# A change to a kernel

A Trainium2 kernel in raw Bass. Each change is traced through the code before it is run; then its result is given, and at the end why.

## The inputs

The reference program's inputs, by name, type and shape:

~~~text
x: float32 [6250, 256]
src: int32 [100000]
dst: int32 [100000]
L0_gnn_W: float32 [4, 64, 256]
L0_gnn_att: float32 [4, 128]
L0_mix_Wqkv: float32 [256, 768]
L0_mix_Wout: float32 [256, 256]
L0_mix_gamma: float32 [256]
L0_ffn_W_gat: float32 [256, 16]
L0_ffn_att_src: float32 [4, 4]
L0_ffn_att_dst: float32 [4, 4]
L0_ffn_b_gat: float32 [16]
L0_ffn_ln_gamma: float32 [16]
L0_ffn_ln_beta: float32 [16]
L0_ffn_W1: float32 [4, 256, 512]
L0_ffn_b1: float32 [4, 512]
L0_ffn_W2: float32 [4, 512, 256]
L0_ffn_b2: float32 [4, 256]
L0_ffn_edge_index: int32 [2, 131072]
~~~

## The kernel

This version passes the check below. Parts that the changes do not touch are left out, as marked.

~~~python
from contextlib import ExitStack
import concourse.bass as bass
from concourse import mybir
P = 128
N = 6250
NT = (N + P - 1) // P
NPAD = NT * P
LAST = N - (NT - 1) * P
D = 256
H = 4
EPS = 1e-5
NEG = -1.0e30
NOWHERE = 1 << 20
HIS = 64
MIX_HEADS, MIX_DIM = 8, 32
EXPERTS, HIDDEN = 4, 512
FFN_BLOCK = 7
F32 = mybir.dt.float32
BF16 = mybir.dt.bfloat16
FP16 = mybir.dt.float16
I32 = mybir.dt.int32
ALU = mybir.AluOpType
ACT = mybir.ActivationFunctionType
AX = mybir.AxisListType.X
class Graph:
    def __init__(self, name, edges, width, chunk, cols, slope):
        self.name, self.edges, self.width, self.chunk, self.cols, self.slope = name, edges, width, chunk, cols, slope
        self.per_head = cols // H
        self.chunks = width // chunk
        self.row = cols + H
        self.state = cols + 2 * H
        assert width % chunk == 0 and self.chunks % 2 == 0 and P * width >= edges
GNN = Graph("gnn", 100000, 784, 14, 256, 0.01)
FFN = Graph("ffn", 131072, 1024, 16, 16, 0.2)
SORT_BLOCKS = P
SORT_TILES = FFN.width // P
PUT_TILES = 2
def first(i):
    return isinstance(i, int) and i == 0
def in_pairs(eng, count, step):
    for s in range(2):
        step(s, 0, s)
    with eng.Fori(1, count // 2) as i:
        for s in range(2):
# ... lines 45 to 50 stand in the diff
    return ap.unsqueeze(2).to_broadcast([P, H, per_head])
class Kernel:
    def __init__(self, nc, io):
        self.nc, self.io = nc, io
        self.keep = ExitStack()
        self.scratch, self.sems = {}, {}
        self.part = "all"
    def sb(self, stack, name, shape, dt=F32):
        return stack.enter_context(self.nc.sbuf_tensor(f"{self.part}_{name}", list(shape), dt))
    def several(self, stack, name, *shapes):
        sizes = [1] * len(shapes)
        for n, shape in enumerate(shapes):
            for d in shape[1:]:
                sizes[n] *= d
        whole, at, views = self.sb(stack, name, [P, sum(sizes)]), 0, []
        for shape, size in zip(shapes, sizes):
            view = whole[0:shape[0], at:at + size]
            if len(shape) == 3:
                view = view.rearrange("p (a b) -> p a b", b=shape[2])
            elif len(shape) == 4:
                view = view.rearrange("p (a b c) -> p a b c", b=shape[2], c=shape[3])
            views.append(view)
            at += size
        return views
    def ps(self, stack, name, shape, dt=F32):
        return stack.enter_context(self.nc.psum_tensor(f"{self.part}_{name}", list(shape), dt))
    def sem(self, stack, name):
        sem = self.nc.alloc_semaphore(f"{self.part}_{name}")
        if stack not in self.sems:
            self.sems[stack] = []
            stack.callback(self.clear_sems, stack)
        self.sems[stack].append(sem)
        return sem
    def clear_sems(self, stack):
        self.nc.clear_and_free_semaphores(self.sems.pop(stack))
        self.nc.all_engine_barrier()
    def dram(self, name, shape, dt=F32):
        t = self.nc.dram_tensor(name, list(shape), dt, kind="Internal").ap()
        self.scratch[name] = t
        return t
    def setup(self):
        nc, io, keep = self.nc, self.io, self.keep
        self.ident = self.sb(keep, "ident", [P, P])
        self.ones = self.sb(keep, "ones", [P, P])
        self.below = self.sb(keep, "below", [P, P])
        self.ed = {g.name: self.sb(keep, f"ed_{g.name}", [P, NT, H]) for g in (GNN, FFN)}
        self.seg_at = {g.name: self.sb(keep, f"seg_at_{g.name}", [P, NT + 1], I32) for g in (GNN, FFN)}
        self.end_at = {g.name: self.sb(keep, f"end_at_{g.name}", [P, NT + 7], I32) for g in (GNN, FFN)}
        self.carry_at = {g.name: self.sb(keep, f"carry_at_{g.name}", [P, NT + 7], I32) for g in (GNN, FFN)}
        self.base_ffn = self.sb(keep, "base_ffn", [P, HIS])
        self.edge_src = {g.name: self.sb(keep, f"src_{g.name}", [P, g.width + 2 * g.chunk], I32)
                         for g in (GNN, FFN)}
        self.row_dram = {"gnn": self.dram("gnn_rows", [NPAD, GNN.row]), "ffn": self.dram("ffn_rows", [NPAD, FFN.row])}
        self.qkv_dram = self.dram("qkv", [NPAD, 3 * D])
        self.seg_dram = {g.name: self.dram(f"seg_{g.name}", [P * g.width, 1 + H]) for g in (GNN, FFN)}
        self.state_dram = {g.name: self.dram(f"state_{g.name}", [P * g.width, g.state]) for g in (GNN, FFN)}
        self.carry_dram = {g.name: self.dram(f"carry_{g.name}", [P, g.state]) for g in (GNN, FFN)}
        self.lo_dram = self.dram("dst_lo", [P, FFN.width], I32)
# ... lines 109 to 144 left out
    def segments(self, g, dst):
# ... lines 146 to 149 left out
        with ExitStack() as here:
# ... lines 151 to 202 left out
            def _(pe):
                def step(n, i, s):
                    pe.wait_ge(hot, n + 1)
                    for u in range(U):
                        mm = pe.matmul(hist[:, :], oh_lo[:, s, u, :], oh_hi[:, s, u, :],
                                       start=(first(n) and u == 0), stop=False, skip_group_check=True)
                    mm.then_inc(counted, 1)
                in_pairs(pe, groups, step)
# ... lines 211 to 214 left out
            def _(dve):
# ... lines 216 to 227 left out
                def step(n, i, s):
                    if not first(i):
                        dve.wait_ge(counted, n - 1)
                    for out, part, size in ((oh_lo, lo, P), (oh_hi, hi, HIS)):
                        ins = dve.tensor_tensor(out[:, s, :, :], iota[:, 0:size].unsqueeze(1).to_broadcast([P, U, size]),
                                                part[:, bass.ds(n * U, U)].unsqueeze(2).to_broadcast([P, U, size]),
                                                ALU.is_equal)
                    ins.then_inc(hot, 1)
                in_pairs(dve, groups, step)
# ... lines 237 to 288 left out
    def norm_stats(self, stack):
# ... lines 290 to 292 left out
        with ExitStack() as here:
# ... lines 294 to 303 left out
            def _(dve):
                dve.memset(eps[:, :], EPS)
                with dve.Fori(0, NT // 7) as i:
                    for u in range(7):
                        dve.bn_stats(st[:, u, :], self.X[:, bass.ds(i * 7 + u, 1), :].rearrange("p a d -> p (a d)"))
# ... lines 309 to 312 left out
                    dve.tensor_copy(mv[:, bass.ds(i * 7, 7), :], mv7[:, :, :])
# ... lines 314 to 322 left out
    def project(self):
# ... lines 324 to 326 left out
        with ExitStack() as here:
            mean, rstd = self.norm_stats(here)
            w_rows = self.sb(here, "w_rows", [P, 2, D])
            att = self.sb(here, "att", [P, 2, 2 * H])
            wz = self.sb(here, "wz", [P, 2, D + 2 * H])
            wqkv = self.sb(here, "wqkv", [P, 2, 3 * D])
            (xn, xt) = self.several(
                here, "turned_rows",
                [P, 2, D],
                [P, 2, 2, P])
            (z_row, qkv, km) = self.several(
                here, "kmax_parts",
                [P, 2, D + 2 * H],
                [P, 2, 3 * D],
                [P, D])
            kcol = self.sb(here, "kcol", [P, 2])
            kdiag = self.sb(here, "kdiag", [P, 2, P])
            tp = self.ps(here, "tp", [P, 2, 512])
            pz, pqk = self.ps(here, "pz", [P, 2, 512]), self.ps(here, "pqk", [P, 2, 512])
            pv = self.ps(here, "pv", [P, 2, 512])
            names = ("att_clear", "w_loaded", "w_turned", "w_ready", "xn_ready", "turned", "xt_ready", "projected",
                     "z_evac", "qk_evac", "km_ready", "k_turned", "k_diag", "k_spread")
            (att_clear, w_loaded, w_turned, w_ready, xn_ready, turned, xt_ready, projected,
             z_evac, qk_evac, km_ready, k_turned, k_diag, k_spread) = (self.sem(here, n) for n in names)
            z_out = [self.sem(here, f"z_out{s}") for s in range(2)]
            qkv_out = [self.sem(here, f"qkv_out{s}") for s in range(2)]
            block = here.enter_context(nc.Block())
            @block.sync
            def _(sp):
                sp.dma_start(w_rows[:, :, :], io["L0_gnn_W"].rearrange("h o i -> (h o) i").rearrange("(k p) i -> p k i", p=P)) \
                  .then_inc(w_loaded, 16)
                sp.dma_start(wqkv[:, :, :], io["L0_mix_Wqkv"].rearrange("(k p) c -> p k c", p=P)).then_inc(w_loaded, 16)
                sp.wait_ge(att_clear, 1)
                for h in range(H):
                    rows = slice(64 * (h % 2), 64 * (h % 2) + 64)
                    for side in range(2):
                        sp.dma_start(att[rows, h // 2, side * H + h:side * H + h + 1],
                                     io["L0_gnn_att"][h, 64 * side:64 * side + 64].rearrange("(o a) -> o a", a=1)) \
                          .then_inc(w_loaded, 16)
                sp.wait_ge(w_loaded, 160)
                def store(t, i, s):
                    sp.wait_ge(z_evac, t + 1)
                    sp.dma_start(self.row_dram["gnn"][bass.ds(t * P, P), :], z_row[:, s, 0:GNN.row]).then_inc(z_out[s], 16)
                    sp.wait_ge(qk_evac, t + 1)
                    sp.dma_start(self.qkv_dram[bass.ds(t * P, P), :], qkv[:, s, :]).then_inc(qkv_out[s], 16)
                in_pairs(sp, NT, store)
                for s in range(2):
                    sp.wait_ge(z_out[s], 16 * ((NT + 1 - s) // 2))
                    sp.wait_ge(qkv_out[s], 16 * ((NT + 1 - s) // 2))
            @block.tensor
            def _(pe):
                pe.wait_ge(w_loaded, 160)
                for k in range(2):
                    for r in range(2):
                        pe.transpose(pz[:, k, r * P:(r + 1) * P], w_rows[:, r, k * P:(k + 1) * P], ident[:, :])
                for k in range(2):
                    for r in range(2):
                        mm = pe.matmul(pqk[:, k, 0:2 * H], w_rows[:, r, k * P:(k + 1) * P], att[:, r, :],
# ... lines 385 to 397 stand in the diff
                        pe.wait_ge(qk_evac, t - 1)
                    for k in range(2):
                        pe.matmul(pz[:, s, 0:D + 2 * H], xt[:, s, k, :], wz[:, k, :], start=(k == 0), stop=(k == 1))
                    for k in range(2):
                        pe.matmul(pqk[:, s, :], xt[:, s, k, :], wqkv[:, k, 0:2 * D], start=(k == 0), stop=(k == 1))
# ... lines 403 to 409 stand in the diff
                mm.then_inc(k_turned, 1)
                pe.wait_ge(k_diag, 1)
                pe.wait_ge(z_evac, NT)
                for k in range(2):
                    mm = pe.matmul(pz[:, 0, k * P:(k + 1) * P], ones[:, :], kdiag[:, k, :], start=True, stop=True)
                mm.then_inc(k_spread, 1)
            @block.scalar
            def _(act):
                act.wait_ge(w_turned, 1)
                for k in range(2):
# ... lines 420 to 430 stand in the diff
                        act.wait_ge(qkv_out[s], i * 16)
                    act.activation(z_row[:, s, :], pz[:, s, 0:D + 2 * H], ACT.Copy)
# ... lines 433 to 449 stand in the diff
                        dve.wait_ge(qkv_out[s], i * 16)
# ... lines 451 to 457 stand in the diff
                dve.tensor_reduce(kcol[:, :], tp[:, :, 0:P], AX, ALU.max)
                dve.drain()
                for k in range(2):
                    ins = dve.tensor_scalar(kdiag[:, k, :], ident[:, :], kcol[:, k:k + 1], None, ALU.mult)
                ins.then_inc(k_diag, 1)
                dve.wait_ge(k_spread, 1)
                dve.tensor_copy(kmax[:, :], pz[:, 0, 0:D])
    def mix(self, room):
        nc, io = self.nc, self.io
        ident, ones, kmax = self.ident, self.ones, self.kmax
        SCALE = MIX_DIM ** -0.5
        G = 7
        groups = NT // G
        assert groups * G == NT
        out = room.rearrange("p k n -> p (k n)").rearrange("p (t d) -> p t d", d=D)
        with ExitStack() as here:
            (loaded, made, wout, gamma, bmask, ctx, rden, cw, qt, mx, sm, st, mv, mv7, std, eps) = self.several(
                here, "mix_parts",
                [P, 2, G * 2 * D],
                [P, 2, G * D],
                [P, 2, D],
                [P, D],
                [P, P],
                [P, 2, P],
                [P, 2],
                [P, 2, D],
                [P, 2, D],
                [P, 2, G * MIX_HEADS],
                [P, 2, G * MIX_HEADS],
                [P, G, 6],
                [P, NT, 2],
                [P, G, 2],
                [P, NT],
                [P, 1])
            pc = [self.ps(here, f"pc{j}", [P, 512]) for j in range(2)]
            pd = [self.ps(here, f"pd{j}", [P, 512]) for j in range(2)]
            pt, pm = self.ps(here, "pt", [P, 2, 512]), self.ps(here, "pm", [P, 2, 512])
            names = ("w_loaded", "shifted", "k_exp", "summed", "ctx_ready", "cw_made", "cw_ready", "q_shifted", "q_exp",
                     "q_ready", "q_turned", "qt_ready", "mixed", "mix_evac", "var_ready", "std_ready")
            (w_loaded, shifted, k_exp, summed, ctx_ready, cw_made, cw_ready, q_shifted, q_exp,
             q_ready, q_turned, qt_ready, mixed, mix_evac, var_ready, std_ready) = (self.sem(here, n) for n in names)
            kv_in = [self.sem(here, f"kv_in{s}") for s in range(2)]
            q_in = [self.sem(here, f"q_in{s}") for s in range(2)]
            block = here.enter_context(nc.Block())
            def kv(s):
                return loaded[:, s, :].rearrange("p (t d) -> p t d", d=2 * D)
            def tiles(tensor, s):
                return tensor[:, s, :].rearrange("p (t d) -> p t d", d=D)
            def q(s):
                return loaded[:, s, 0:G * D]
            def rows_of(g):
                return bass.ds(g * (G * P), G * P)
            def row(tensor, t):
                return tensor[:, bass.ds(t, 1), :].rearrange("p a d -> p (a d)")
            @block.sync
            def _(sp):
                sp.dma_start(wout[:, :, :], io["L0_mix_Wout"].rearrange("(k p) c -> p k c", p=P)).then_inc(w_loaded, 16)
                sp.dma_start(gamma[:, :], io["L0_mix_gamma"].partition_broadcast(P)).then_inc(w_loaded, 16)
                def load_kv(g, i, s):
                    if not first(i):
# ... lines 518 to 520 left out
                in_pairs(sp, groups, load_kv)
                def load_q(g, i, s):
                    if first(i):
# ... lines 524 to 528 left out
                in_pairs(sp, groups, load_q)
            @block.tensor
            def _(pe):
                def context(g, i, s):
                    pe.wait_ge(k_exp, g + 1)
                    for u in range(G):
                        head = first(g) and u == 0
# ... lines 536 to 544 left out
                in_pairs(pe, groups, context)
# ... lines 546 to 551 left out
                def rows_out(g, i, s):
                    def turn(u):
                        for j in range(2):
                            mm = pe.transpose(pt[:, (s + u) % 2, j * P:(j + 1) * P], tiles(made, s)[:, u, j * P:(j + 1) * P],
                                              ident[:, :])
                        mm.then_inc(q_turned, 1)
                    pe.wait_ge(q_ready, g + 1)
                    turn(0)
                    for u in range(G):
                        t, slot = g * G + u, (s + u) % 2
                        if u < G - 1:
                            turn(u + 1)
                        pe.wait_ge(qt_ready, t + 1)
                        if not (first(g) and u < 2):
# ... lines 566 to 570 left out
                in_pairs(pe, groups, rows_out)
            @block.scalar
            def _(act):
# ... lines 574 to 576 left out
                in_pairs(act, groups, exp_k)
                def copies(g, s):
                    for u in range(G):
                        t, slot = g * G + u, (s + u) % 2
                        act.wait_ge(q_turned, t + 1)
                        if not (first(g) and u < 2):
                            act.wait_ge(mixed, t - 1)
                        act.activation(qt[:, slot, :], pt[:, slot, 0:D], ACT.Copy).then_inc(qt_ready, 1)
                        act.wait_ge(mixed, t + 1)
                        act.activation(row(out, t), pm[:, slot, 0:D], ACT.Copy).then_inc(mix_evac, 1)
                def step(g, i, s):
                    act.wait_ge(q_shifted, g + 1)
                    act.activation(made[:, s, :], made[:, s, :], ACT.Exp).then_inc(q_exp, 1)
                    if not first(g):
                        copies(g - 1, 1 - s)
                in_pairs(act, groups, step)
# ... lines 593 to 596 left out
            def _(dve):
# ... lines 598 to 603 left out
                def shift_k(g, i, s):
                    dve.wait_ge(kv_in[s], i * 16 + 16)
                    if not first(i):
# ... lines 607 to 609 left out
                in_pairs(dve, groups, shift_k)
# ... lines 611 to 624 left out
                def shift_q(g, i, s):
# ... lines 626 to 628 left out
                    if not first(i):
# ... lines 630 to 640 left out
                def stats(g):
# ... lines 642 to 648 left out
                    dve.tensor_copy(mv[:, bass.ds(g * G, G), :], mv7[:, :, :])
                    dve.drain()
                def step(g, i, s):
                    shift_q(g, i, s)
                    if not first(g):
                        normalise_q(g - 1, 1 - s)
                    if not first(i):
                        stats(g - 2)
                in_pairs(dve, groups, step)
# ... lines 658 to 665 left out
                with dve.Fori(0, groups) as g:
                    for u in range(G):
                        t = g * G + u
                        dve.tensor_scalar(row(out, t), row(out, t), mv[:, bass.ds(t, 1), 0], std[:, bass.ds(t, 1)],
                                          ALU.subtract, ALU.mult)
                    dve.drain()
                    block7 = out[:, bass.ds(g * G, G), :]
                    dve.tensor_tensor(block7, block7, gamma[:, :].unsqueeze(1).to_broadcast([P, G, D]), ALU.mult)
                    dve.drain()
                    x7 = self.X[:, bass.ds(g * G, G), :]
                    dve.tensor_tensor(x7, x7, block7, ALU.add)
    def sort_columns(self, stack):
# ... lines 678 to 685 left out
        with ExitStack() as here:
            raw, rawf = self.sb(here, "raw", [P, W], I32), self.sb(here, "rawf", [P, W])
            di, hif = self.sb(here, "di", [P, W], I32), self.sb(here, "hif", [P, W])
            tp = self.ps(here, "tp", [P, 2, 512])
# ... lines 690 to 698 left out
            def _(pe):
                for n in range(2):
                    pe.wait_ge(raw_ready, n + 1)
                    for j in range(T):
                        mm = pe.transpose(tp[:, j // 4, (j % 4) * P:(j % 4 + 1) * P], rawf[:, j * P:(j + 1) * P], ident[:, :])
                    mm.then_inc(raw_turned, 1)
            @block.vector
            def _(dve):
                turned = tp[:, :, :].rearrange(flat)
# ... lines 708 to 732 left out
    def sort_parts(self, stack):
# ... lines 734 to 738 left out
        iota_w, iota_b, iota_p, earlier = self.iota_w, self.iota_b, self.iota_p, self.earlier
# ... lines 740 to 752 left out
        S, Q = T - PUT_TILES, PUT_TILES
# ... lines 754 to 766 left out
        class Steps:
            def sp_load(sp, b, i, s):
                if not first(i):
                    sp.wait_ge(hot, b - 1)
                sp.dma_start(row_d[:, s, :], dst[bass.ds(b * W, W)].partition_broadcast(P)).then_inc(rows_in[s], 16)
                sp.dma_start(row_lo[:, s, :], self.lo_dram[bass.ds(b, 1), :].rearrange("a w -> (a w)")
                             .partition_broadcast(P)).then_inc(rows_in[s], 16)
            def dve_prepare(dve, b, i, s):
                dve.drain()
                dve.wait_ge(rows_in[s], i * 32 + 32)
                if not first(i):
                    dve.wait_ge(looked_up, b * T - T)
                dve.tensor_scalar(oht[:, s, :], row_lo[:, s, :], iota_p[:, 0:1], None, ALU.is_equal)
                for out, part, size in ((oh_lo, lo, P), (oh_hi, hi, HIS)):
                    dve.tensor_tensor(out[:, s, :, :], iota_b[:, 0:size].unsqueeze(1).to_broadcast([P, T, size]),
                                      part[:, :, bass.ds(b, 1)].to_broadcast([P, T, size]), ALU.is_equal)
                for j in range(T):
                    ins = dve.scalar_tensor_tensor(equal[:, j, :], row_d[:, s, j * P:(j + 1) * P], dcol[:, j, bass.ds(b, 1)],
# ... lines 785 to 797 left out
            def act_tables(act, b):
                for j in range(T):
                    act.wait_ge(table_next, b * T + (j + 1))
                    act.activation(free_sb[:, j % 2, :], free[:, 0:HIS], ACT.Copy).then_inc(table_ready, 1)
            def dve_positions(dve, b, s, turn):
# ... lines 803 to 808 left out
                if not first(turn):
                    dve.wait_ge(scattered[s], turn * (16 * S))
                dve.tensor_tensor(away_at[:, s, :], slot[:, s, Q:T], intra[:, s, Q:T], ALU.add)
                dve.tensor_tensor(away_src[:, s, :], src_lo[:, Q:T, bass.ds(b, 1)].rearrange("p t b -> p (t b)"),
                                  src_hi[:, Q:T, bass.ds(b, 1)].rearrange("p t b -> p (t b)"), ALU.add) \
# ... lines 814 to 821 left out
                if not first(turn):
                    dve.wait_ge(put_done[s], turn)
# ... lines 824 to 827 left out
            def act_sources(act, b, s):
                for n in range(Q):
                    act.wait_ge(hot_w, b * Q + (n + 1))
                    act.activation(put_hi[:, s * Q + n, :], oh_p[:, s * Q + n, :], ACT.Copy, scale=src_hi[:, n, bass.ds(b, 1)])
                    act.activation(put_lo[:, s * Q + n, :], oh_p[:, s * Q + n, :], ACT.Copy, scale=src_lo[:, n, bass.ds(b, 1)]) \
# ... lines 833 to 945 left out
    def chunk_parts(self, g, stack, fin, finm):
        W, T, C, R, S, K = g.width, g.chunk, g.cols, g.row, g.state, g.per_head
# ... lines 948 to 965 left out
        class Steps:
# ... lines 967 to 981 left out
            def dve_logits(dve, c, i, s):
                at = bass.ds(c * T, T)
# ... lines 984 to 986 left out
                if not first(i):
# ... lines 988 to 1009 left out
            def dve_weigh(dve, c, s):
# ... lines 1011 to 1017 left out
                dve.tensor_copy(idx[:, s, :], src[:, bass.ds((c + 2) * T, T)]).then_inc(idx_ready, 1)
# ... lines 1019 to 1024 left out
            def act_rows(act, c, i, s):
                act.wait_ge(scanned, c + 1)
                if not first(i):
                    act.wait_ge(stored[s], i * 16)
                act.activation(rows[:, s, :, 0:C + H].rearrange("p t c -> p c t"), y[:, s, :, 1:T + 1], ACT.Copy)
                act.activation(rows[:, s, :, C + H:S].rearrange("p t h -> p h t"), m[:, s, :, 1:T + 1], ACT.Copy) \
                   .then_inc(rows_ready, 1)
            def sp_store(sp, c, s):
                sp.wait_ge(rows_ready, c + 1)
                sp.dma_start(by_part[:, bass.ds(c * T, T), :], rows[:, s, :, :]).then_inc(stored[s], 16)
# ... lines 1035 to 1043 left out
        C, S, K = g.cols, g.state, g.per_head
# ... lines 1045 to 1144 left out
        both = GNN.chunks // 2 - 1
# ... lines 1146 to 1277 left out
    def ffn_and_experts(self, fin, finm, xt_all):
# ... lines 1279 to 1286 left out
        with ExitStack() as here:
# ... lines 1288 to 1301 left out
            def walk(eng, step, rest):
                for e in range(EXPERTS):
                    step(0, e, e)
                with eng.Fori(1, blocks) as b:
                    for e in range(EXPERTS):
                        step(b, e, b * EXPERTS + e)
                if rest is not None:
                    with eng.Fori(blocks * EXPERTS, pairs) as i:
                        rest(i)
            @block.gpsimd
            def _(pool):
                bound = pool.to_reg(NPAD - 1)
                in_pairs(pool, FFN.chunks, lambda c, i, s: edge.pool_gather(pool, bound, c, s))
            @block.sync
            def _(sp):
# ... lines 1317 to 1323 left out
                def step(b, e, q):
                    edge.sp_store(sp, q * 2, 0)
                    edge.sp_store(sp, q * 2 + 1, 1)
                    sp.wait_ge(out_used, q * B + B)
                    sp.dma_start(by_tile[:, bass.ds(b * B, B), e, :], yrow[:, e % 2, :, :]).then_inc(y_out[e % 2], 16)
# ... lines 1329 to 1331 left out
                walk(sp, step, rest)
# ... lines 1333 to 1336 left out
            def _(pe):
                pe.wait_ge(w_loaded, 16 * EXPERTS * (3 + FT))
                def step(b, e, q):
                    for f in range(FT):
                        for half in range(2):
                            n = f * 2 + half
                            if not (begun(q, e) and n < 4):
                                pe.wait_ge(hid_ready, q * EH + (n - 3))
                            for k in range(2):
                                mm = pe.matmul(ph[:, n % 4, 0:HALF], w1[:, e, k, f * P:(f + 1) * P],
                                               xt_all[:, k, bass.ds(b * (B * P) + half * HALF, HALF)],
                                               start=(k == 0), stop=(k == 1))
                            mm.then_inc(hid_made, 1)
                    pe.wait_ge(hid_ready, q * EH + EH)
                    for t in range(B):
                        slot = (e * B + t) % 4
                        if not (begun(q, e) and t < 4):
                            pe.wait_ge(out_used, q * B + (t - 3))
                        pe.matmul(po[:, slot, 0:D], self.ones[0:1, :], b2[:, e, :], start=True, stop=False)
                        for f in range(FT):
                            mm = pe.matmul(po[:, slot, 0:D], hid[:, f, t * P:(t + 1) * P], w2[:, e, f, :],
                                           start=False, stop=(f == FT - 1))
                        mm.then_inc(out_made, 1)
                walk(pe, step, None)
            @block.scalar
            def _(act):
# ... lines 1363 to 1366 left out
                def step(b, e, q):
                    chunk(q * 2, q, 0)
                    if not begun(q, e):
                        act.wait_ge(out_made, q * B)
                    for f in range(FT):
                        for half in range(2):
                            n = f * 2 + half
                            act.wait_ge(hid_made, q * EH + (n + 1))
                            act.activation(hid[:, f, half * HALF:(half + 1) * HALF], ph[:, n % 4, 0:HALF],
                                           ACT.Gelu, bias=b1[:, e, f:f + 1]).then_inc(hid_ready, 1)
                    chunk(q * 2 + 1, q, 1)
# ... lines 1378 to 1380 left out
                walk(act, step, rest)
            @block.vector
            def _(dve):
# ... lines 1384 to 1388 left out
                def step(b, e, q):
                    chunk(q * 2, q, 0)
                    chunk(q * 2 + 1, q, 1)
                    if not (isinstance(q, int) and q < 2):
                        dve.wait_ge(y_out[e % 2], (b * (EXPERTS // 2) + e // 2) * 16)
                    for t in range(B):
                        dve.wait_ge(out_made, q * B + (t + 1))
                        dve.tensor_copy(yrow[:, e % 2, t, :], po[:, (e * B + t) % 4, 0:D]).then_inc(out_used, 1)
# ... lines 1397 to 1399 left out
                walk(dve, step, rest)
# ... lines 1401 to 1445 left out
    def gather_nodes(self, g, own=None, agg=None):
        nc = self.nc
        C, S, K = g.cols, g.state, g.per_head
# ... lines 1449 to 1452 left out
        with ExitStack() as here:
# ... lines 1454 to 1468 left out
            def _(pool):
# ... lines 1470 to 1478 left out
                in_pairs(pool, groups, gather)
            @block.scalar
            def _(act):
                def step(q, i, s):
                    act.wait_ge(shift_ready, q + 1)
                    flat = d[:, s, 0:parts, :, :].rearrange("p a g h -> p (a g h)")
                    act.activation(flat, flat, ACT.Exp).then_inc(exp_ready, 1)
                in_pairs(act, groups, step)
            @block.vector
            def _(dve):
                def prefill(q, s):
                    dve.memset(st[:, s, :, :, 0:C + H], 0.0)
                    dve.memset(st[:, s, :, :, C + H:S], NEG)
                    dve.tensor_copy(idx[:, s, 0, :], self.end_at[g.name][:, bass.ds(q * G, G)])
                    dve.tensor_copy(idx[:, s, 1, :], self.carry_at[g.name][:, bass.ds(q * G, G)]).then_inc(ready, 1)
# ... lines 1494 to 1499 left out
                def step(q, i, s):
                    at = bass.ds(q * G, G)
                    dve.drain()
                    dve.wait_ge(got[s], (i + 1) * (32 * G))
                    m0, m1 = st[:, s, :, 0, C + H:S], st[:, s, :, 1, C + H:S]
                    dve.tensor_tensor(mstar[:, :, :], m0, m1, ALU.max)
                    dve.drain()
                    if own is not None:
                        own_m = own[1][:, at, :]
                        dve.tensor_tensor(mstar[:, :, :], mstar[:, :, :], own_m, ALU.max)
                        dve.drain()
                        dve.tensor_tensor(d[:, s, 2, :, :], own_m, mstar[:, :, :], ALU.subtract)
                    dve.tensor_tensor(d[:, s, 0, :, :], m0, mstar[:, :, :], ALU.subtract)
                    dve.tensor_tensor(d[:, s, 1, :, :], m1, mstar[:, :, :], ALU.subtract)
                    dve.drain()
                    dve.sem_inc(shift_ready, 1)
                    dve.wait_ge(exp_ready, q + 1)
                    dve.tensor_tensor(by_head(ya[:, :, :]), by_head(st[:, s, :, 0, 0:C]), over_head(d[:, s, 0, :, :]), ALU.mult)
                    dve.tensor_tensor(by_head(yb[:, :, :]), by_head(st[:, s, :, 1, 0:C]), over_head(d[:, s, 1, :, :]), ALU.mult)
                    dve.tensor_tensor(den[:, :, :], st[:, s, :, 0, C:C + H], d[:, s, 0, :, :], ALU.mult)
                    dve.tensor_tensor(den2[:, :, :], st[:, s, :, 1, C:C + H], d[:, s, 1, :, :], ALU.mult)
                    dve.drain()
                    if not (isinstance(q, int) and q >= groups - 2):
                        prefill(q + 2, s)
                    dve.tensor_tensor(ya[:, :, :], ya[:, :, :], yb[:, :, :], ALU.add)
                    dve.tensor_tensor(den[:, :, :], den[:, :, :], den2[:, :, :], ALU.add)
                    dve.drain()
                    if own is not None:
                        dve.tensor_tensor(by_head(yb[:, :, :]), by_head(own[0][:, at, :]), over_head(d[:, s, 2, :, :]), ALU.mult)
                        dve.tensor_tensor(den[:, :, :], den[:, :, :], d[:, s, 2, :, :], ALU.add)
                        dve.drain()
                        dve.tensor_tensor(ya[:, :, :], ya[:, :, :], yb[:, :, :], ALU.add)
                        dve.tensor_scalar(den[:, :, :], den[:, :, :], 1e-16, None, ALU.add)
                    else:
                        dve.tensor_scalar(den[:, :, :], den[:, :, :], 1e-16, None, ALU.max)
                    dve.drain()
                    dve.reciprocal(den[:, :, :], den[:, :, :])
                    dve.drain()
                    if own is None:
                        dve.tensor_tensor(by_head(ya[:, :, :]), by_head(ya[:, :, :]), over_head(den[:, :, :]), ALU.mult)
                        dve.drain()
                        dve.tensor_tensor(self.X[:, at, :], self.X[:, at, :], ya[:, :, :], ALU.add)
                    else:
                        dve.tensor_tensor(by_head(agg[:, at, :]), by_head(ya[:, :, :]), over_head(den[:, :, :]), ALU.mult)
                in_pairs(dve, groups, step)
    def project_ffn(self, own_h, own_m, xt_all):
        nc, io = self.nc, self.io
        C = FFN.cols
        ident = self.ident
        with ExitStack() as here:
            mean, rstd = self.norm_stats(here)
            att = self.sb(here, "att", [C, 2 * H])
            w = self.sb(here, "w_ffn", [P, 2, C + 2 * H])
            wt = self.sb(here, "w_turned_sb", [C, 2, P])
            (xn, xt, rows, own) = self.several(
                here, "row_parts",
                [P, 2, D],
                [P, 2, 2, P],
                [P, 2, C + 2 * H],
                [P, NT, H])
            tp, pz, pw = self.ps(here, "tp", [P, 2, 512]), self.ps(here, "pz", [P, 2, 512]), self.ps(here, "pw", [P, 512])
            names = ("att_clear", "w_loaded", "w_turned", "wt_ready", "w_made", "w_ready", "xn_ready", "turned", "xt_ready",
                     "projected", "evac")
            (att_clear, w_loaded, w_turned, wt_ready, w_made, w_ready, xn_ready, turned, xt_ready, projected, evac) = \
                (self.sem(here, n) for n in names)
            stored = [self.sem(here, f"stored{s}") for s in range(2)]
            block = here.enter_context(nc.Block())
            @block.sync
            def _(sp):
                sp.dma_start(w[:, :, 0:C], io["L0_ffn_W_gat"].rearrange("(k p) c -> p k c", p=P)).then_inc(w_loaded, 16)
                sp.wait_ge(att_clear, 1)
                for side, name in enumerate(("L0_ffn_att_src", "L0_ffn_att_dst")):
                    for h in range(H):
                        sp.dma_start(att[h * EXPERTS:(h + 1) * EXPERTS, side * H + h:side * H + h + 1],
                                     io[name][h, :].rearrange("(e a) -> e a", a=1)).then_inc(w_loaded, 16)
                sp.wait_ge(w_loaded, 144)
                def store(t, i, s):
                    sp.wait_ge(evac, t + 1)
                    sp.dma_start(self.row_dram["ffn"][bass.ds(t * P, P), :], rows[:, s, 0:FFN.row]).then_inc(stored[s], 16)
                in_pairs(sp, NT, store)
                for s in range(2):
                    sp.wait_ge(stored[s], 16 * ((NT + 1 - s) // 2))
            @block.tensor
            def _(pe):
                pe.wait_ge(w_loaded, 144)
                for k in range(2):
                    mm = pe.transpose(tp[0:C, k, 0:P], w[:, k, 0:C], ident[:, :])
                mm.then_inc(w_turned, 1)
                pe.wait_ge(wt_ready, 1)
                for k in range(2):
# ... lines 1590 to 1609 stand in the diff
                for k in range(2):
                    ins = act.activation(wt[:, k, :], tp[0:C, k, 0:P], ACT.Copy)
                ins.then_inc(wt_ready, 1)
                act.wait_ge(w_made, 1)
# ... lines 1614 to 1625 stand in the diff
                    act.activation(rows[:, s, :], pz[:, s, 0:C + 2 * H], ACT.Copy)
                    flat = "p a h -> p (a h)"
                    act.activation(own_h[:, bass.ds(t, 1), :].rearrange(flat), pz[:, s, 0:C], ACT.Copy)
# ... lines 1629 to 1635 stand in the diff
                def step(t, i, s):
                    if not first(i):
                        dve.wait_ge(turned, t - 1)
                    dve.tensor_scalar(xn[:, s, :], self.X[:, bass.ds(t, 1), :].rearrange("p a d -> p (a d)"),
                                      mean[:, bass.ds(t, 1)], rstd[:, bass.ds(t, 1)], ALU.subtract, ALU.mult) \
                       .then_inc(xn_ready, 1)
                in_pairs(dve, NT, step)
                dve.wait_ge(evac, NT)
                dve.tensor_tensor(own[:, :, :], own[:, :, :], self.ed["ffn"][:, :, :], ALU.add)
                dve.drain()
                dve.scalar_tensor_tensor(own_m[:, :, :], own[:, :, :], FFN.slope, own[:, :, :], ALU.mult, ALU.max)
    def route(self, agg, gate):
        nc, io = self.nc, self.io
        C = FFN.cols
        with ExitStack() as here:
            (par, y, sq, mean, var, std, eps, sc, rank, cmp, tops, is_top, ex, ws) = self.several(
                here, "route_parts",
                [P, 3, C],
                [P, NT, C],
                [P, NT, C],
                [P, NT],
                [P, NT],
                [P, NT],
                [P, 1],
                [P, NT, EXPERTS],
                [P, NT, EXPERTS],
                [P, NT, EXPERTS],
                [P, 2, NT],
                [P, 2, NT, EXPERTS],
                [P, NT],
                [P, 2, NT])
            par_in, var_ready, std_ready, diff_ready, ex_ready = \
                (self.sem(here, n) for n in ("par_in", "var_ready", "std_ready", "diff_ready", "ex_ready"))
            block = here.enter_context(nc.Block())
            @block.sync
            def _(sp):
                for n, name in enumerate(("L0_ffn_b_gat", "L0_ffn_ln_gamma", "L0_ffn_ln_beta")):
                    sp.dma_start(par[:, n, :], io[name].partition_broadcast(P)).then_inc(par_in, 16)
            @block.scalar
            def _(act):
                act.wait_ge(var_ready, 1)
                act.activation(std[:, :], var[:, :], ACT.Sqrt, bias=eps[:, 0:1], scale=1.0 / C).then_inc(std_ready, 1)
                act.wait_ge(diff_ready, 1)
                act.activation(ex[:, :], ex[:, :], ACT.Exp).then_inc(ex_ready, 1)
            @block.vector
            def _(dve):
                def op(call, *args):
                    call(*args)
                    dve.drain()
                def over_nodes(ap):
                    return ap.unsqueeze(1).to_broadcast([P, NT, C])
                def over(ap, n):
                    return ap.unsqueeze(2).to_broadcast([P, NT, n])
                dve.memset(eps[:, :], EPS)
                dve.wait_ge(par_in, 48)
                op(dve.tensor_tensor, y[:, :, :], agg[:, 0:NT, :], over_nodes(par[:, 0, :]), ALU.add)
                op(dve.tensor_reduce, mean[:, :], y[:, :, :], AX, ALU.add)
# ... lines 1693 to 1732 left out
    def run(self, out):
        def begin(part):
            self.part = part
        with self.keep:
# ... lines 1737 to 1757 left out
            with ExitStack() as later:
# ... lines 1759 to 1765 left out
                xt_all = self.sb(later, "xt_all", [P, 2, NPAD])
                with ExitStack() as with_x:
# ... lines 1768 to 1770 left out
                    self.mix(xt_all)
# ... lines 1772 to 1774 left out
                    self.project_ffn(own_h, own_m, xt_all)
                    begin("x_stored")
                    self.store_x()
                with ExitStack() as mine:
# ... lines 1779 to 1782 left out
                    self.ffn_and_experts(fin, finm, xt_all)
# ... lines 1784 to 1809 left out
~~~

## The check

Each version is built for the chip and then run in the instruction-level simulator with its race detector on. The run must end, and the outputs must be finite and agree with the reference within bounds. A version can fail by a data race, a semaphore race, a deadlock, NaN or inf, wrong values, a read of memory that it has not written, or a refusal by the build. The simulator fills memory that was never written with NaN and refuses most reads of bytes that still belong to an earlier tile.

## Change 1, to the kernel above

~~~diff
--- before.py
+++ after.py
@@ -45,6 +45,13 @@
             step(i * 2 + s, i, s)
     if count % 2:
         step(count - 1, count // 2, 0)
+def in_two_stages(eng, count, front, back):
+    def step(t, i, s):
+        front(t, i, s)
+        if not first(t):
+            back(t - 1, i - 1 if s == 0 else i, 1 - s)
+    in_pairs(eng, count, step)
+    back(count - 1, (count - 1) // 2, (count - 1) % 2)
 def tile_rows(t):
     return LAST if isinstance(t, int) and t == NT - 1 else P
 def heads(ap, per_head):
@@ -385,13 +392,14 @@
                                        start=(r == 0), stop=(r == 1))
                 mm.then_inc(w_turned, 1)
                 pe.wait_ge(w_ready, 1)
-                def step(t, i, s):
+                def turn(t, i, s):
                     pe.wait_ge(xn_ready, t + 1)
                     if not first(i):
                         pe.wait_ge(xt_ready, t - 1)
                     for k in range(2):
                         mm = pe.transpose(tp[:, s, k * P:(k + 1) * P], xn[:, s, k * P:(k + 1) * P], ident[:, :])
                     mm.then_inc(turned, 1)
+                def products(t, i, s):
                     pe.wait_ge(xt_ready, t + 1)
                     if not first(i):
                         pe.wait_ge(z_evac, t - 1)
@@ -403,7 +411,7 @@
                     for k in range(2):
                         mm = pe.matmul(pv[:, s, 0:D], xt[:, s, k, :], wqkv[:, k, 2 * D:3 * D], start=(k == 0), stop=(k == 1))
                     mm.then_inc(projected, 1)
-                in_pairs(pe, NT, step)
+                in_two_stages(pe, NT, turn, products)
                 pe.wait_ge(km_ready, 1)
                 for k in range(2):
                     mm = pe.transpose(tp[:, k, 0:P], km[:, k * P:(k + 1) * P], ident[:, :])
@@ -420,11 +428,12 @@
                     act.activation(wz[:, k, 0:D], pz[:, k, 0:D], ACT.Copy)
                     ins = act.activation(wz[:, k, D:D + 2 * H], pqk[:, k, 0:2 * H], ACT.Copy)
                 ins.then_inc(w_ready, 1)
-                def step(t, i, s):
+                def copy_turned(t, i, s):
                     act.wait_ge(turned, t + 1)
                     if not first(i):
                         act.wait_ge(projected, t - 1)
                     act.activation(xt[:, s, :, :].rearrange("p k n -> p (k n)"), tp[:, s, 0:D], ACT.Copy).then_inc(xt_ready, 1)
+                def copy_products(t, i, s):
                     act.wait_ge(projected, t + 1)
                     if not first(i):
                         act.wait_ge(z_out[s], i * 16)
@@ -433,17 +442,18 @@
                     act.activation(self.ed["gnn"][:, bass.ds(t, 1), :].rearrange("p a h -> p (a h)"),
                                    pz[:, s, D + H:D + 2 * H], ACT.Copy)
                     act.activation(qkv[:, s, 2 * D:3 * D], pv[:, s, 0:D], ACT.Copy).then_inc(z_evac, 1)
-                in_pairs(act, NT, step)
+                in_two_stages(act, NT, copy_turned, copy_products)
             @block.vector
             def _(dve):
                 dve.memset(att[:, :, :], 0.0).then_inc(att_clear, 1)
                 dve.memset(km[:, :], NEG)
-                def step(t, i, s):
+                def normalise(t, i, s):
                     if not first(i):
                         dve.wait_ge(turned, t - 1)
                     dve.tensor_scalar(xn[:, s, :], self.X[:, bass.ds(t, 1), :].rearrange("p a d -> p (a d)"),
                                       mean[:, bass.ds(t, 1)], rstd[:, bass.ds(t, 1)], ALU.subtract, ALU.mult) \
                        .then_inc(xn_ready, 1)
+                def take_products(t, i, s):
                     dve.drain()
                     dve.wait_ge(projected, t + 1)
                     if not first(i):
@@ -451,7 +461,7 @@
                     rows = tile_rows(t)
                     dve.tensor_tensor(km[0:rows, :], km[0:rows, :], pqk[0:rows, s, D:2 * D], ALU.max)
                     dve.tensor_copy(qkv[:, s, 0:2 * D], pqk[:, s, :]).then_inc(qk_evac, 1)
-                in_pairs(dve, NT, step)
+                in_two_stages(dve, NT, normalise, take_products)
                 dve.drain()
                 dve.sem_inc(km_ready, 1)
                 dve.wait_ge(k_turned, 1)
@@ -1590,20 +1600,21 @@
                     mm = pe.matmul(pw[:, k * 2 * H:(k + 1) * 2 * H], wt[:, k, :], att[:, :], start=True, stop=True)
                 mm.then_inc(w_made, 1)
                 pe.wait_ge(w_ready, 1)
-                def step(t, i, s):
+                def turn(t, i, s):
                     pe.wait_ge(xn_ready, t + 1)
                     if not first(i):
                         pe.wait_ge(xt_ready, t - 1)
                     for k in range(2):
                         mm = pe.transpose(tp[:, s, k * P:(k + 1) * P], xn[:, s, k * P:(k + 1) * P], ident[:, :])
                     mm.then_inc(turned, 1)
+                def products(t, i, s):
                     pe.wait_ge(xt_ready, t + 1)
                     if not first(i):
                         pe.wait_ge(evac, t - 1)
                     for k in range(2):
                         mm = pe.matmul(pz[:, s, 0:C + 2 * H], xt[:, s, k, :], w[:, k, :], start=(k == 0), stop=(k == 1))
                     mm.then_inc(projected, 1)
-                in_pairs(pe, NT, step)
+                in_two_stages(pe, NT, turn, products)
             @block.scalar
             def _(act):
                 act.wait_ge(w_turned, 1)
@@ -1614,12 +1625,13 @@
                 for k in range(2):
                     ins = act.activation(w[:, k, C:C + 2 * H], pw[:, k * 2 * H:(k + 1) * 2 * H], ACT.Copy)
                 ins.then_inc(w_ready, 1)
-                def step(t, i, s):
+                def copy_turned(t, i, s):
                     act.wait_ge(turned, t + 1)
                     if not first(i):
                         act.wait_ge(projected, t - 1)
                     act.activation(xt[:, s, :, :].rearrange("p k n -> p (k n)"), tp[:, s, 0:D], ACT.Copy).then_inc(xt_ready, 1)
                     act.activation(xt_all[:, :, bass.ds(t * P, P)], tp[:, s, 0:D].rearrange("p (k n) -> p k n", k=2), ACT.Copy)
+                def copy_products(t, i, s):
                     act.wait_ge(projected, t + 1)
                     if not first(i):
                         act.wait_ge(stored[s], i * 16)
@@ -1629,7 +1641,7 @@
                     act.activation(own[:, bass.ds(t, 1), :].rearrange(flat), pz[:, s, C:C + H], ACT.Copy)
                     act.activation(self.ed["ffn"][:, bass.ds(t, 1), :].rearrange(flat), pz[:, s, C + H:C + 2 * H], ACT.Copy) \
                        .then_inc(evac, 1)
-                in_pairs(act, NT, step)
+                in_two_stages(act, NT, copy_turned, copy_products)
             @block.vector
             def _(dve):
                 dve.memset(att[:, :], 0.0).then_inc(att_clear, 1)
~~~

### Trace

1. Hunks in order.
   - Hunk 1 adds `in_two_stages`: it calls `front(t)`, then `back(t-1)` with shifted `i` and slot `1-s`, and ends with `back(count-1)`.
   - Hunks 2 and 3 split the PE step of `project` into `turn` and `products` (`tp`, `xt`, `pz`, `pqk`, `pv`; `xn_ready`, `turned`, `xt_ready`, `z_evac`, `qk_evac`, `projected`).
   - Hunk 4 and part of hunk 5 split the ACT step of `project` into `copy_turned` and `copy_products` (`tp` to `xt`, `pz` to `z_row`, `pv` to `qkv`, `ed`).
   - The rest of hunk 5 and hunk 6 split the DVE step into `normalise` and `take_products` (`xn`, `km`, `pqk`, `qkv`).
   - Hunk 7 splits PE in `project_ffn` (`tp`, `xt`, `pz`; `evac`).
   - Hunks 8 and 9 split ACT in `project_ffn` (`tp` to `xt` and `xt_all`, `pz` to `rows`, `own_h`, `own`, `ed`). Its DVE loop remains one stage.

2. Indices of `in_two_stages`. NT = (6250+127)//128 = 49.
   - Prologue: front(0), front(1), back(0,0,0).
   - Fori i=1: front(2,1,0), back(1,i-1,1), front(3,1,1), back(2,i,0).
   - Middle trip i=12: front(24), back(23,11,1), front(25), back(24,12,0).
   - Last: i=24 is the odd tail: front(48,24,0), back(47,23,1), then the closing back(48,24,0).
   - Each back tile appears once, with slot t%2 and index t//2.
   - At i=1 the argument `i - 1` is an expression, so `first` is false and waits are emitted. Do they ask for too much? `z_evac, t - 1` is 0 at t=1, and `z_out[s], i * 16` is 0. They pass at once.
   - `tile_rows(48)` still receives the int 48 in the closing call, so LAST=106 is applied.

3. Deadlock in `project`.
   - PE order is turn0, turn1, prod0, turn2, prod1. ACT order is ct0, ct1, cp0, ct2, cp1. DVE order is n0, n1, take0, n2, take1.
   - turn2 needs `xn_ready` 3, so it needs n2, which follows take0, which needs `projected` 1 from prod0. prod0 precedes turn2 on PE and needs only `xt_ready` 1 from ct0.
   - ct2 needs `turned` 3 and `projected` 1. cp0 before it needs `projected` 1. prod1 needs `xt_ready` 2 from ct1, which is before cp0.
   - At t=24, turn24 needs n24 after take22, hence prod22, which is before turn24. prod22 needs `z_evac` 21 from cp20, which comes before ct22. No cycle.

4. Buffers in `project`.
   - `tp[s]`: turn(t) waits `xt_ready, t - 1`, the copy of tile t-2. In this function ct has a single activation reading `tp`, and that instruction carries the increment. The increment on the engine instruction fires on its completion, so the bank is free.
   - `xt[s]`: ct(t) waits `projected, t - 1`, so the products of t-2 are done.
   - `xn[s]`: n(t) waits `turned, t - 1`.
   - `pz`/`pv`: prod(t) waits `z_evac, t - 1`, raised by the last ACT read of the tile. `pqk` is covered by `qk_evac, t - 1`, raised by the later DVE read, `tensor_copy`. Is the earlier `km` tensor_tensor read also finished then? It precedes the copy on the strict FIFO VectorE.
   - `km` accumulates across tiles. `take_products` still starts with `dve.drain()`, so take(t) does not read a stale `km` from take(t-1).
   - `z_row[s]` and `qkv[s]` are guarded by `z_out[s]`/`qkv_out[s]` at 16 times the tile's own pair index, which is the number of earlier stores of that slot. At tile 47 the value is 23*16, matching stores of tiles 1,3,...,45 (23 of them).

5. Tail of `project`. The `km` transpose reuses `tp` after `km_ready`. prod48 waited `xt_ready` 49, so both `tp` slots are read. The spread matmul waits `z_evac, NT`. DVE raises `km_ready` after a drain following take48. These close.

6. `project_ffn`, bank `tp[s]`. The ACT front stage is:
   `act.activation(xt..., tp[:, s, 0:D], ACT.Copy).then_inc(xt_ready, 1)`
   followed by `act.activation(xt_all[:, :, bass.ds(t * P, P)], tp[:, s, 0:D]..., ACT.Copy)`.
   The second read of `tp[s]` comes after the increment and has none of its own. Does anything order it before PE rewrites that slot at t+2?

7. The old order first. PE ran turn(t-1), prod(t-1), turn(t). prod(t-1) waited `xt_ready, t`, raised by the first activation of tile t-1, which stands behind tile t-2's `xt_all` copy on ACT. ScalarE is strict FIFO, so that wait covered the second read of tile t-2 before turn(t).

8. The new order at t=2. PE runs turn0, turn1, prod0, turn2.
   - turn1 has `xn_ready` 2 and no `xt_ready` wait.
   - prod0 waits `xt_ready` 1, raised by the first activation of tile 0, and has no `evac` wait because i is int 0.
   - turn2 waits `xn_ready` 3 and `xt_ready` 1.
   - `xn_ready` 3 comes from DVE, whose loop waits only `turned, t - 1` = 1, a PE increment. It carries nothing from ACT.
   So at turn2 PE knows only that the first activation of tile 0 has ended. The `xt_all` copy of tile 0 reads `tp[:, 0, 0:256]` while turn2 writes `tp[:, 0, 0:256]`.

9. Could `evac` cover it in later trips? At t=24, prod22 before turn24 waits `evac` 21, raised by cp20. On ACT cp20 runs after ct21 and before ct22, so it precedes the `xt_all` copy of tile 22. prod22's `xt_ready` 23 is the first activation of tile 22, again before the second. The wait that would cover it, `xt_ready` 24, belongs to prod23, after turn24. The race recurs every trip, up to turn48 against tile 46.

10. Timing. After `xt_ready` 1 the PE has only prod0's two 24-column matmuls before turn2, while ACT starts a 256-element copy, at least 186 + 213 ns by the Trainium skill's ScalarE page. Overlap is plausible, and the PSUM page says a TensorE write and a ScalarE read in one bank and quadrant collide.

11. Other `project_ffn` accesses. `xt[s]` is guarded by `projected, t - 1`; `pz[s]` by `evac, t - 1` raised by the last of four reads; `rows[s]` by `stored[s], i * 16`. The wait graph has no cycle: turn(t) depends on DVE n(t), which needs only `turned` t-1, and ct(t) needs prod(t-2), earlier on PE. `own` is read after `evac, NT`. These close.

12. Weighing. Indexing, counts and `project` hold. The one fault is the unordered pair in `project_ffn`: the ACT `xt_all` read of `tp[s]` for tile t-2 against the PE transpose of tile t. No semaphore path exists on any schedule, so the forecast is that the race detector reports it on PSUM `tp`.

Verdict before the run: it fails with a data race (chance of passing: 4 in 100).

### Result

The version failed with a data race.

~~~text
PsumBankConflict: PSUM bank conflict (core 0): PE WRITE(project_ffn_tp) and the earlier Activation READ(project_ffn_tp) both use PSUM bank 0, partitions 0-31, and nothing orders them: the earlier instruction is Activation instruction #2314 and engine PE is only synchronized with Activation instructions through #2313.
Prior Instruction I-5851 : ACT Activation out=[dt.float32@ffn_xt_all_set:[[12544, 128], [6272, 2], [1, 128]]] in=[dt.float32@project_ffn_tp_set:[[1024, 128], [1, 256]], 0, 1, 0] func=ActivationFunctionType.Copy 
Current Instruction I-5809 :  PE Matmult wait:S[project_ffn_xt_ready]>=R[PE_tmp_5806] out=[dt.float32@project_ffn_tp_set:[[1024, 128], [1, 128]]] in=[dt.float32@setup_ident_set:[[128, 128], [1, 128]], dt.float32@project_ffn_row_parts_set:[[1268, 128], [1, 128]]] start_tensor_calc=True stop_tensor_calc=True is_transpose=True tile_size=(128, 128) tile_position=(0, 0) 
~~~

## Trying a fix

Step 8 found this: Activation #2314 is the `xt_all` copy reading `tp` in bank 0, #2313 the `xt` copy carrying `xt_ready`, and the PE Matmult the `turn` transpose. A repair must raise `xt_ready` after both reads; `project` has only one.

~~~diff
--- before.py
+++ after.py
@@ -1630,6 +1630,7 @@
                     if not first(i):
                         act.wait_ge(projected, t - 1)
-                    act.activation(xt[:, s, :, :].rearrange("p k n -> p (k n)"), tp[:, s, 0:D], ACT.Copy).then_inc(xt_ready, 1)
-                    act.activation(xt_all[:, :, bass.ds(t * P, P)], tp[:, s, 0:D].rearrange("p (k n) -> p k n", k=2), ACT.Copy)
+                    act.activation(xt[:, s, :, :].rearrange("p k n -> p (k n)"), tp[:, s, 0:D], ACT.Copy)
+                    act.activation(xt_all[:, :, bass.ds(t * P, P)], tp[:, s, 0:D].rearrange("p (k n) -> p k n", k=2), ACT.Copy) \
+                       .then_inc(xt_ready, 1)
                 def copy_products(t, i, s):
                     act.wait_ge(projected, t + 1)
~~~

With the increment on the `xt_all` copy, `xt_ready, t - 1` in `turn` covers both reads of `tp[s]` for tile t-2. `products` still finds `xt` complete, because ScalarE runs the two copies in order. The count stays one per tile, so no wait value changes, and the second copy waits for nothing, so no cycle arises. A later fault hidden by this early stop is the remaining risk, and a small one. Chance of passing: 95 in 100.

The patched version passed the check.

The pass confirms that raising `xt_ready` at the `xt_all` copy orders both `tp` reads before the later transpose; the patched version was not run on a chip. The patch cures the fault and keeps the staging. It gives up one overlap: `products` of a tile now also waits for its `xt_all` copy, which it does not read. A separate semaphore on that copy, awaited in `turn`, would order the read as well and keep `xt_ready` early (not run). So the sentence that a repair must raise `xt_ready` after both reads is too strict: the rewrite has to wait for both reads, by whichever semaphore.

## Why change 1 failed

A write that reuses a slot has to be ordered after the last read of it. By the Trainium skill's PSUM page, a TensorE write and a ScalarE read of one bank and quadrant must be ordered. Before the change, prod(t-1)'s wait for `xt_ready` t gave that order; the change puts it after turn(t), whose own wait covers only the first of the two reads. The page measures collisions as error 1004 and mostly wrong read data, so a chip run could end so when they overlap (not run).

The trace in hindsight. The forecast of failure was right. Steps 6 to 8 decided it, and they hold. Step 9 correctly shows that `evac` 21 comes from cp20, ahead of tile 22's copies, so it does not cover turn24. The patched version's pass agrees with steps 2 to 5 and 11, which found no further fault in indices, waits or `project`. Step 10's overlap on a chip stays not run.

To carry over. When a step is split into software-pipelined stages, check for each reused slot, in PSUM or SBUF, that some wait ahead of the rewrite covers the last read of the slot; a read that follows the increment may have been covered only by a wait for the next tile, which the new order can move behind the rewrite.
